# A change to a kernel

A Trainium2 kernel in raw Bass. Each change is traced through the code before it is run; then its result is given, and at the end why.

## The inputs

From the reference program:

~~~python
kernel_name = 'mk_gnn_preln_d1_gnn_r32_8821ce'
_drawn_inputs = setup_inputs
def setup_inputs(seed: int=0):
    np.random.seed(seed)
    _w = jnp.asarray
    def _rec_inputs():
        import jax
        import jax.numpy as jnp
        _gk = jax.random.key(seed)
        x = -0.000202 + 1 * jax.random.normal(jax.random.fold_in(_gk, 1), (50000, 128), jnp.float32)
        src = jax.random.randint(jax.random.fold_in(_gk, 2), (25000,), 0, 50000, jnp.int32)
        dst = jnp.minimum((50000 * jax.random.uniform(jax.random.fold_in(_gk, 3), (25000,)) ** 2.0).astype(jnp.int32), 49999)
        _o = jnp.argsort(dst, stable=True)
        src = src[_o]
        dst = dst[_o]
        edge_attr_32 = 0.000196303 + 1.00016 * jax.random.normal(jax.random.fold_in(_gk, 11), (25000, 32), jnp.float32)
        return (x, src, dst, edge_attr_32)
    x, src, dst, edge_attr_32 = _rec_inputs()
    def _L0_gnn_setup():
        import jax, jax.numpy as jnp
        import numpy as np
        N = 50000
        E = 25000
        NODE_DIM = 128
        EDGE_DIM = 32
        HIDDEN = 128
        def _linear_params(key, fan_in, fan_out):
            kw, kb = jax.random.split(key)
            bound = 1.0 / np.sqrt(fan_in)
            W = jax.random.uniform(kw, (fan_in, fan_out), minval=-bound, maxval=bound, dtype=jnp.float32)
            b = jax.random.uniform(kb, (fan_out,), minval=-bound, maxval=bound, dtype=jnp.float32)
            return (W, b)
        key = jax.random.key(seed)
        ks = jax.random.split(key, 7)
        h = jax.random.normal(ks[0], (N, NODE_DIM), dtype=jnp.float32)
        edge_index = jax.random.randint(ks[1], (2, E), 0, N, dtype=jnp.int64)
        edge_attr = jax.random.normal(ks[2], (E, EDGE_DIM), dtype=jnp.float32)
        Wm1, bm1 = _linear_params(ks[3], 2 * NODE_DIM + EDGE_DIM, HIDDEN)
        Wm2, bm2 = _linear_params(ks[4], HIDDEN, HIDDEN)
        Wu1, bu1 = _linear_params(ks[5], NODE_DIM + HIDDEN, HIDDEN)
        Wu2, bu2 = _linear_params(ks[6], HIDDEN, NODE_DIM)
        return {'h': h, 'edge_attr': edge_attr, 'Wm1': Wm1, 'bm1': bm1, 'Wm2': Wm2, 'bm2': bm2, 'Wu1': Wu1, 'bu1': bu1, 'Wu2': Wu2, 'bu2': bu2, 'edge_index': edge_index}
    _L0_gnn_all = _L0_gnn_setup()
    _L0_gnn_in = {k: v for k, v in _L0_gnn_all.items() if k in ('Wm1', 'bm1', 'Wm2', 'bm2', 'Wu1', 'bu1', 'Wu2', 'bu2')}
    del _L0_gnn_all
    return {'x': x, 'src': src, 'dst': dst, 'edge_attr_32': edge_attr_32, 'L0_gnn_Wm1': _L0_gnn_in['Wm1'], 'L0_gnn_bm1': _L0_gnn_in['bm1'], 'L0_gnn_Wm2': _L0_gnn_in['Wm2'], 'L0_gnn_bm2': _L0_gnn_in['bm2'], 'L0_gnn_Wu1': _L0_gnn_in['Wu1'], 'L0_gnn_bu1': _L0_gnn_in['bu1'], 'L0_gnn_Wu2': _L0_gnn_in['Wu2'], 'L0_gnn_bu2': _L0_gnn_in['bu2']}
def setup_inputs(seed=0):
    import zlib
    import numpy as np
    out = dict(_drawn_inputs(seed))
    spreads = {}
    factors = {'edge_attr_32': 8.0,
     'L0_gnn_Wm1': 6.792,
     'L0_gnn_bm1': 25.389,
     'L0_gnn_Wm2': 4.96,
     'L0_gnn_bm2': 33.164,
     'L0_gnn_bu1': 6.228,
     'L0_gnn_bu2': 4.107}
    for name, (base, spread) in spreads.items():
        noise = np.random.default_rng([zlib.crc32(name.encode()), seed]).standard_normal(out[name].shape)
        drawn = base * np.exp(spread * noise) if base else spread * noise
        out[name] = jnp.asarray(drawn.astype(out[name].dtype))
    for name, factor in factors.items():
        out[name] = (out[name] * factor).astype(out[name].dtype)
    return out
~~~

## The kernel

This version passes the check below. Parts that the changes do not touch are left out, as marked.

~~~python
from contextlib import ExitStack
import numpy as np
import concourse.bass as bass
from concourse import mybir
F32 = mybir.dt.float32
F32R = mybir.dt.float32r
I32 = mybir.dt.int32
ALU = mybir.AluOpType
ACT = mybir.ActivationFunctionType
AX_X = mybir.AxisListType.X
P = 128
N, E, D, DE = 50000, 25000, 128, 32
W = 4 * P
STEPS = -(-E // W)
ET = 4 * STEPS
SPARE = 3
GROUPS = -(-N // W)
LAST = N - W
NEW = (GROUPS - 1) * W
EPS = 1e-5
STAT = 12
TABLE = 18
assert GROUPS == 2 * STEPS and (NEW - LAST) % 4 == 0
def run_steps(eng, total, first, last, unroll, body):
    first, last = -(-first // unroll) * unroll, last // unroll * unroll
    for s in range(first):
        body(s, s % unroll, s // unroll)
    with eng.Fori(first // unroll, last // unroll) as use:
        for slot in range(unroll):
            body(use * unroll + slot, slot, use)
    for s in range(last, total):
        body(s, s % unroll, s // unroll)
def at_least(s, k):
    return not isinstance(s, int) or s >= k
def below(s, k):
    return not isinstance(s, int) or s < k
def build(nc, x, ends, dst_rows, dst_cols, edge_t, wm1, bm1, wm2, bm2, wu1, bu1, wu2, bu2, out):
    with ExitStack() as ctx:
        def sb(name, shape, dt=F32, on=ctx):
            return on.enter_context(nc.sbuf_tensor(name, shape, dt))
        def ps(name, shape, dt=F32):
            return ctx.enter_context(nc.psum_tensor(name, shape, dt))
        def sem(name):
            return ctx.enter_context(nc.semaphore(name))
        ht_d = nc.dram_tensor("ht_scratch", (GROUPS, P, W), F32).ap()
        xh_d = nc.dram_tensor("xh_scratch", (GROUPS, P, W), F32).ap()
        ext_d = nc.dram_tensor("extremes_scratch", (2, ET), F32).ap()
        rng_d = nc.dram_tensor("ranges_scratch", (GROUPS, 2), I32).ap()
        w_src, w_dst, w_msg = sb("w_src", [P, D]), sb("w_dst", [P, D]), sb("w_msg", [P, D])
        w_edge = sb("w_edge", [DE, D])
        w_uh, w_ua, w_out = sb("w_uh", [P, D]), sb("w_ua", [P, D]), sb("w_out", [P, D])
        b_m1, b_m2, b_u1 = sb("b_m1", [P, 1]), sb("b_m2", [P, 1]), sb("b_u1", [P, 1])
        b_out = sb("b_out", [P, W])
# ... lines 54 to 58 left out
        ht_i, xh_i = sb("ht_i", [P, 4, W]), sb("xh_i", [P, 4, W])
        banks = [ps(f"bank{i}", [P, W]) for i in range(8)]
# ... lines 61 to 70 left out
        s_sd = sem("sd_ready")
        s_zv = sem("z_by_vector")
        s_za = sem("z_by_scalar")
        s_xh = sem("xh_ready")
        s_tr = sem("transposed")
        s_ht = sem("ht_ready")
        s_m1, s_m2, s_msg = sem("m1_summed"), sem("m2_summed"), sem("msg_summed")
        s_m1t, s_m2t, s_msgs = sem("m1t_ready"), sem("m2t_ready"), sem("msgs_ready")
        s_sto = [sem(f"scratch_stored{i}") for i in range(2)]
        s_ldh = [sem(f"ht_loaded{i}") for i in range(4)]
        s_ldx = [sem(f"xh_loaded{i}") for i in range(4)]
        s_hot, s_hot_x = sem("onehots_ready"), sem("more_onehots_ready")
        s_hi, s_hi_x = sem("high_parts_ready"), sem("more_high_parts_ready")
        s_lo, s_lo_x = sem("low_parts_ready"), sem("more_low_parts_ready")
        s_used = [sem(f"further_tiles_used{i}") for i in range(2)]
        s_agg = sem("u_summed")
        s_ut = sem("u_ready")
        s_xb = sem("xh_biased")
        s_o = sem("out_summed")
        s_fin = sem("out_ready")
        s_out = [sem(f"out_stored{i}") for i in range(4)]
        def load_group(sp, g, slot):
            sp.dma_start(ht_i[:, slot, :], ht_d[g]).then_inc(s_ldh[slot], 16)
            sp.dma_start(xh_i[:, slot, :], xh_d[g]).then_inc(s_ldx[slot], 16)
        with ExitStack() as one:
            ident = sb("ident", [P, P], on=one)
            ends_all = sb("ends_all", [P, STEPS, 8], I32, on=one)
            ends_now = sb("ends_now", [P, 4, 8], I32, on=one)
            dst_i = sb("dst_i", [P, ET + SPARE], I32, on=one)
            minus_i = sb("minus_i", [P, GROUPS], I32, on=one)
# ... lines 101 to 115 left out
            ht = sb("ht", [P, 2, 4, W], on=one)
# ... lines 117 to 121 left out
            spare = zn[:, 1, :, :].rearrange("p t d -> p (t d)")[0:GROUPS]
            reaches, hit = spare[:, 0:ET], spare[:, ET:2 * ET]
            ahead, behind = spare[:, 2 * ET:3 * ET], spare[:, 3 * ET:4 * ET]
            rows_f = xh_o[0:ET // 2, 0, 0, 0:2 * P].rearrange("q (k e) -> q k e", k=2)
            node_i = xh_o[:, 0, 1, :].bitcast(I32)
            up_i, down_i = xh_o[:, 1, 0, 0:ET].bitcast(I32), xh_o[:, 1, 0, ET:2 * ET].bitcast(I32)
            p_tr, (p_m1, p_m2, p_msg) = banks[0:4], banks[4:7]
            def sync_1(sp):
                sp.dma_start(ends_all[:], ends).then_inc(s_idx, 16)
                sp.dma_start(rows_i[:], dst_rows).then_inc(s_ext, 16)
                def load_nodes(s, slot):
                    if below(s, STEPS - 1):
                        sp.dma_start(xn[:, slot].rearrange("p (h j) d -> p h (j d)", h=2),
                                     x[bass.ds(s * 2 * W, 2 * W), :].rearrange("(h p j) d -> p h (j d)", h=2, p=P)
                                     ).then_inc(s_xn[slot], 16)
                    else:
                        for h, row in enumerate((s * 2 * W, LAST)):
                            sp.dma_start(xn[:, slot, 4 * h:4 * h + 4],
                                         x[row:row + W, :].rearrange("(p j) d -> p j d", p=P)).then_inc(s_xn[slot], 16)
                    sp.dma_start(edge[:, slot], edge_t[:, bass.ds(s * W, W)]).then_inc(s_xn[slot], 16)
                load_nodes(0, 0)
                sp.dma_start(dst_i[:], dst_cols).then_inc(s_ext, 16)
                sp.dma_start(b_m1[:], bm1).then_inc(s_w, 16)
                sp.dma_start(b_m2[:], bm2).then_inc(s_w, 16)
                sp.dma_start(b_u1[:], bu1).then_inc(s_w, 16)
                sp.wait_ge(s_pre, 3)
                for a in range(2):
                    sp.dma_start(ext_d[a].rearrange("(q k) -> q k", k=2), ext[:, a, :]).then_inc(s_ext, 16)
                load_nodes(1, 1)
                sp.wait_ge(s_ext, 64)
                for a in range(2):
                    sp.dma_start(ext_all[:, a, :], ext_d[a].partition_broadcast(P)).then_inc(s_ext, 16)
                for to, of in ((w_src, wm1[0:D]), (w_dst, wm1[D:2 * D]), (w_edge, wm1[2 * D:2 * D + DE]), (w_msg, wm2),
                               (w_ua, wu1[D:2 * D])):
                    sp.dma_start(to[:], of).then_inc(s_w, 16)
                load_nodes(2, 2)
                load_nodes(3, 3)
                for to, of in ((w_uh, wu1[0:D]), (w_out, wu2), (b_out, bu2)):
                    sp.dma_start(to[:], of).then_inc(s_w, 16)
                sp.wait_ge(s_pre, TABLE)
                sp.dma_start(rng_d, rng_i[:]).then_inc(s_rng, 16)
                sp.wait_ge(s_rng, 16)
                sp.dma_start(ranges[:], rng_d.rearrange("(o g) c -> o (g c)", o=1)).then_inc(s_rng, 16)
                def body(s, slot, use):
                    if below(s, STEPS) and at_least(s, 4):
                        sp.wait_ge(s_xh, 2 * (s - 3))
                        sp.wait_ge(s_m1, s - 3)
                        load_nodes(s, slot)
                    if at_least(s, 3):
                        to, half = bass.ds(2 * (s - 3), 2), (slot + 1) % 2
                        sp.wait_ge(s_ht, 4 * (s - 2))
                        sp.dma_start(ht_d[to].rearrange("g p f -> p g f"), ht[:, half, 2:4]).then_inc(s_sto[half], 16)
                        sp.wait_ge(s_xh, 2 * (s - 2))
                        sp.dma_start(xh_d[to].rearrange("g p f -> p g f"), xh_o[:, half]).then_inc(s_sto[half], 16)
                run_steps(sp, STEPS + 3, 4, STEPS - 1, 4, body)
                for g in range(4):
                    load_group(sp, g, g)
                sp.wait_ge(s_rng, 32)
                for half in range(2):
                    sp.wait_ge(s_sto[half], 32 * ((STEPS + 1 - half) // 2))
            def gpsimd_1(pool):
                pool.iota(base_i[:], [[0, 1]], base=0, channel_multiplier=W).then_inc(s_cst, 1)
                pool.iota(up_i, [[1, ET]], base=1, channel_multiplier=0).then_inc(s_cst, 1)
                pool.iota(down_i, [[-1, ET]], base=ET, channel_multiplier=0).then_inc(s_cst, 1)
                pool.iota(node_i, [[1, 4], [4, P]], base=0, channel_multiplier=0).then_inc(s_cst, 1)
                pool.iota(minus_i[:], [[-W, GROUPS]], base=0, channel_multiplier=0).then_inc(s_cst, 1)
                pool.memset(ident[:], 0.0).then_inc(s_cst, 1)
                pool.memset(msgs[:, ET:, :], 0.0).then_inc(s_cst, 1)
                pool.wait_ge(s_idx, 16)
                pool.tensor_copy(ends_now[:, 0], ends_all[:, 0, :]).then_inc(s_cp, 1)
                def body(s, slot, use):
                    pool.wait_ge(s_cp, s + 1)
                    if at_least(s, 4):
                        pool.wait_ge(s_tr, 4 * (s - 3) - 2)
                    if below(s, STEPS - 1):
                        if at_least(s, 3):
                            pool.wait_ge(s_xg[(slot + 1) % 4], 128 * use + (128 if slot == 3 else 0))
                        pool.tensor_copy(ends_now[:, (slot + 1) % 4], ends_all[:, s + 1, :]).then_inc(s_cp, 1)
                    for t in range(8):
                        pool.indirect_dma_start(
                            xg[:, slot, t, :], None, x,
                            bass.IndirectOffsetOnAxis(ap=ends_now[:, slot, t:t + 1], axis=0)).then_inc(s_xg[slot], 16)
                    if not at_least(s, 1):
                        pool.wait_ge(s_cst, 6)
                        pool.affine_select(out=ident[:], in_=ident[:], compare_op=ALU.not_equal, fill=1.0, base=0,
                                           pattern=[[-1, P]], channel_multiplier=1).then_inc(s_cst, 1)
# ... lines 208 to 235 left out
            VECTOR_TILES = 9
            def vector_1(dve):
                steps = [0]
                def did(ins, wait=True):
                    steps[0] += 1
                    ins.then_inc(s_pre, 1)
                    if wait:
                        dve.wait_ge(s_pre, steps[0])
                start_table(dve, did)
                def stat_of_nodes(s, slot, t):
                    dve.bn_stats(bn[:, slot % 2, 8 + t, :], xn[:, slot, t, :])
                def stat_of_ends(s, slot, use):
                    dve.wait_ge(s_xg[slot], 128 * use + 128)
                    for t in range(8):
                        ins = dve.bn_stats(bn[:, slot % 2, t, :], xg[:, slot, t, :])
                    ins.then_inc(s_stat, 1)
                def statistics(s, slot, between):
                    half = slot % 2
# ... lines 254 to 261 left out
                    dve.scalar_tensor_tensor(out=sq[:], in0=diff[:], scalar=0.25, in1=diff[:], op0=ALU.mult,
                                             op1=ALU.mult).then_inc(s_stat, 1)
                    dve.tensor_scalar(mean[:, half], pair[:, :, 0], 0.5, None, ALU.mult).then_inc(s_stat, 1)
                    between(1)
                    dve.wait_ge(s_stat, STAT * s + 5)
                    dve.scalar_tensor_tensor(out=var[:], in0=pair[:, :, 1], scalar=1.0 / D, in1=sq[:], op0=ALU.mult,
                                             op1=ALU.add).then_inc(s_stat, 1)
                    between(2)
                    dve.wait_ge(s_stat, STAT * s + 6)
                    dve.tensor_scalar(veps[:], var[:], EPS, None, ALU.add).then_inc(s_stat, 1)
                    for i in range(3, 6):
                        between(i)
# ... lines 274 to 290 left out
                def x_plus_h(s, slot, h):
                    half = slot % 2
                    dve.scalar_tensor_tensor(
                        out=xh_o[:, half, h, :].rearrange("p (j d) -> p j d", j=4), in0=zn[:, half, 4 * h:4 * h + 4, :],
                        scalar=0.0, in1=xn[:, slot, 4 * h:4 * h + 4, :], op0=ALU.max, op1=ALU.add).then_inc(s_xh, 1)
                def normalise(s, slot):
                    if at_least(s, 2):
                        dve.wait_ge(s_tr, 4 * (s - 1))
                        dve.wait_ge(s_xh, 2 * (s - 1))
                    for t in range(VECTOR_TILES):
                        if t < 8:
                            of = to = xg[:, slot, t, :]
                        else:
                            of, to = xn[:, slot, t - 8, :], zn[:, slot % 2, t - 8, :]
                        ins = dve.tensor_scalar(to, of, mean[:, slot % 2, t:t + 1], rstd[:, slot % 2, t:t + 1],
                                                ALU.subtract, ALU.mult)
                        if t in (3, 7, VECTOR_TILES - 1):
                            ins.then_inc(s_zv, 1)
                def body(s, slot, use):
                    prev, prev2 = (slot - 1) % 4, (slot - 2) % 4
                    if below(s, STEPS):
                        dve.wait_ge(s_xn[slot], 32 * use + 32 + (0 if below(s, STEPS - 1) else 16))
                    def between(i):
                        if i < 8 and below(s, STEPS):
                            stat_of_nodes(s, slot, i)
                        if i == 8 and at_least(s, 2):
                            dve.wait_ge(s_za, 2 * (s - 1))
                            dve.wait_ge(s_zv, 3 * (s - 1))
                            if at_least(s, 4):
                                dve.wait_ge(s_sto[slot % 2], 64 * use + (32 if slot >= 2 else 0) - 32)
                        if i >= 8 and at_least(s, 2):
                            x_plus_h(s - 2, prev2, i - 8)
                    if at_least(s, 1) and below(s, STEPS + 1):
                        statistics(s - 1, prev, between)
                        normalise(s - 1, prev)
                    else:
                        for i in range(10):
                            between(i)
                    if not at_least(s, 1):
                        finish_table(dve, did)
                        assert steps[0] == TABLE
                    if below(s, STEPS):
                        stat_of_ends(s, slot, use)
                run_steps(dve, STEPS + 2, 4, STEPS - 1, 4, body)
            def scalar_1(act):
                act.wait_ge(s_w, 16 * 11)
                def body(s, slot, use):
                    has_norm, has_msg = at_least(s, 1) and below(s, STEPS + 1), at_least(s, 2)
                    prev = (slot - 1) % 4
                    def normalise(tiles):
                        for t in tiles:
                            ins = act.activation(zn[:, prev % 2, t - 8, :], xn[:, prev, t - 8, :], ACT.Identity,
                                                 bias=shift[:, prev % 2, t:t + 1], scale=rstd[:, prev % 2, t:t + 1])
                        ins.then_inc(s_za, 1)
                    def relu(qs):
                        for q in qs:
                            act.wait_ge(s_tr, 4 * (s - 1) + q + 1)
                            act.activation(ht[:, prev % 2, q, :], p_tr[q][:], ACT.Relu).then_inc(s_ht, 1)
                    if has_norm:
                        act.wait_ge(s_stat, STAT * (s - 1) + 7)
                        act.activation(sd[:], veps[:], ACT.Sqrt).then_inc(s_sd, 1)
                    if has_msg:
                        act.wait_ge(s_m1, s - 1)
                        act.activation(m1t[:], p_m1[:], ACT.Relu, bias=b_m1[:]).then_inc(s_m1t, 1)
                    if has_norm:
                        act.wait_ge(s_stat, STAT * (s - 1) + 12)
                        normalise(range(VECTOR_TILES, 12))
                    if has_msg:
                        act.wait_ge(s_m2, s - 1)
                        act.activation(m2t[:], p_m2[:], ACT.Relu, bias=b_m2[:]).then_inc(s_m2t, 1)
                    if has_norm:
                        normalise(range(12, 16))
                    if has_norm:
                        if at_least(s, 3):
                            act.wait_ge(s_sto[prev % 2], 64 * use + (-32, 0, 0, 32)[slot])
                        relu(range(2))
                    if has_msg:
                        act.wait_ge(s_msg, s - 1)
                        act.activation(msgs[:, bass.ds(4 * (s - 2), 4), :], p_msg[:].rearrange("p (j d) -> p j d", j=4),
                                       ACT.Copy).then_inc(s_msgs, 1)
                    if has_norm:
                        relu(range(2, 4))
                run_steps(act, STEPS + 2, 4, STEPS - 1, 4, body)
            def tensor_1(pe):
                pe.wait_ge(s_w, 16 * 11)
                pe.wait_ge(s_cst, 8)
                def transposes(s, slot, qs):
                    for q in qs:
                        pe.wait_ge(s_zv, 3 * s + min(q, 2) + 1)
                        if q >= 2:
                            pe.wait_ge(s_za, 2 * s + q - 1)
                        if at_least(s, 1):
                            pe.wait_ge(s_ht, 4 * (s - 1) + q + 1)
                        for j in range(4):
                            of = xg[:, slot, 4 * q + j, :] if q < 2 else zn[:, slot % 2, 4 * (q - 2) + j, :]
                            ins = pe.transpose(p_tr[q][:, j * P:(j + 1) * P], of, ident[:])
                        ins.then_inc(s_tr, 1)
                def messages(s, slot, use, part):
                    if part == 0:
                        pe.wait_ge(s_ht, 4 * s + 2)
                        pe.wait_ge(s_xn[slot], 32 * use + 32 + (0 if below(s, STEPS - 1) else 16))
                        if at_least(s, 1):
                            pe.wait_ge(s_m1t, s)
                        pe.matmul(p_m1[:], w_src[:], ht[:, slot % 2, 0, :], start=True, stop=False)
                        pe.matmul(p_m1[:], w_dst[:], ht[:, slot % 2, 1, :], start=False, stop=False)
                        pe.matmul(p_m1[:], w_edge[:], edge[:, slot, :], start=False, stop=True).then_inc(s_m1, 1)
                    if part == 1:
                        pe.wait_ge(s_m1t, s + 1)
                        pe.matmul(p_m2[:], w_msg[:], m1t[:], start=True, stop=True).then_inc(s_m2, 1)
                    if part == 2:
                        pe.wait_ge(s_m2t, s + 1)
                        if at_least(s, 1):
                            pe.wait_ge(s_msgs, s)
                        for j in range(4):
                            ins = pe.matmul(p_msg[:, j * D:(j + 1) * D], m2t[:, j * P:(j + 1) * P], w_ua[:],
                                            start=True, stop=True)
                        ins.then_inc(s_msg, 1)
                def body(s, slot, use):
                    prev, prev2 = (slot - 1) % 4, (slot - 2) % 4
                    for part, qs in enumerate(((), (0, 1), (2, 3))):
                        if at_least(s, 2):
                            messages(s - 2, prev2, use - (slot < 2), part)
                        if at_least(s, 1) and below(s, STEPS + 1):
                            transposes(s - 1, prev, qs)
                run_steps(pe, STEPS + 2, 4, STEPS - 1, 4, body)
# ... lines 416 to 418 left out
                block.vector(vector_1)
                block.scalar(scalar_1)
                block.tensor(tensor_1)
        with ExitStack() as two:
            hot = sb("hot", [P, 10, W], F32R, on=two)
            high, low = sb("high", [P, 10, D], F32R, on=two), sb("low", [P, 10, D], F32R, on=two)
            u_t = sb("u_t", [P, 2, W], on=two)
            out_o = sb("out_o", [P, 4, W], on=two)
            p_agg, p_out = banks[0:2], banks[2:4]
            def sync_2(sp):
                def store(g, slot):
                    sp.wait_ge(s_fin, g + 1)
                    if below(g, GROUPS - 1):
                        rows, of = out[bass.ds(g * W, W), :], out_o[:, slot, :]
                    else:
                        rows, of = out[NEW:N, :], out_o[(NEW - LAST) // 4:P, slot, :]
                    sp.dma_start(rows.rearrange("(p j) d -> p (j d)", j=4), of).then_inc(s_out[slot], 16)
                def body(g, slot, use):
                    if below(g, GROUPS) and at_least(g, 4):
                        sp.wait_ge(s_fin, g - 3)
                        load_group(sp, g, slot)
                    if at_least(g, 4):
                        store(g - 4, slot)
                run_steps(sp, GROUPS + 4, 4, GROUPS, 4, body)
                for slot in range(4):
                    sp.wait_ge(s_out[slot], 16 * len(range(slot, GROUPS, 4)))
            class EdgeTiles:
                def __init__(self, eng, name):
                    self.eng = eng
                    self.regs = [eng.alloc_register(f"{name}_range{i}") for i in range(2)]
                    self.count = eng.alloc_register(f"{name}_count")
                    eng.reg_mov(self.count, 0)
                    self.in_pair = [eng.alloc_register(f"{name}_in_pair{i}") for i in range(2)]
                    for count in self.in_pair:
                        eng.reg_mov(count, 1)
                def up_to(self):
                    self.eng.reg_add(self.count, self.count, 1)
                    return self.eng.snap(self.count, min_val=1, max_val=GROUPS * ET)
                def wait_for_slot(self, pair):
                    count = self.in_pair[pair]
                    self.eng.wait_ge(s_used[pair], self.eng.snap(count, min_val=1, max_val=GROUPS * ET))
                    self.eng.reg_add(count, count, 1)
                def visit(self, g, par, regular, more):
                    eng = self.eng
                    eng.load(self.regs, ranges[0:1, bass.ds(g * 2, 2)])
                    lo = eng.snap(self.regs[0], min_val=0, max_val=ET - 2)
                    hi = eng.snap(self.regs[1], min_val=2, max_val=ET)
                    regular(lo, 2 * par, 0)
                    with eng.If(hi > lo + 2):
                        more(lo + 2, 4 + par, None)
                    with eng.If(hi > lo + 3):
                        with eng.Fori(lo + 3, hi, 4) as k:
                            more(k, 6, 0)
                            more(k + 1, 7, 0)
                            with eng.If(hi > k + 2):
                                more(k + 2, 8, 1)
                                more(k + 3, 9, 1)
                    regular(lo + 1, 2 * par + 1, 1)
            def gpsimd_2(pool):
                tiles = EdgeTiles(pool, "pool")
                def body(g, slot, use):
                    def part(k, at):
                        return pool.tensor_tensor(low[:, at, :], msgs[:, k, :], high[:, at, :].bitcast(F32), ALU.subtract)
                    def regular(k, at, n):
                        pool.wait_ge(s_hi, 2 * g + n + 1)
                        part(k, at).then_inc(s_lo, 1)
                    def more(k, at, pair):
                        pool.wait_ge(s_hi_x, tiles.up_to())
                        part(k, at).then_inc(s_lo_x, 1)
                    tiles.visit(g, slot % 2, regular, more)
                    pool.wait_ge(s_ldx[slot], 16 * use + 16)
                    pool.tensor_tensor(xh_i[:, slot, :], xh_i[:, slot, :], b_out[:], ALU.add).then_inc(s_xb, 1)
                run_steps(pool, GROUPS, 4, GROUPS, 4, body)
            def vector_2(dve):
                tiles = EdgeTiles(dve, "dve")
                def onehots(g, slot):
                    def onehot(k, at):
                        return dve.tensor_scalar(hot[:, at, :], node[:], dst_f[:, bass.ds(k, 1)],
                                                 minus_base[:, bass.ds(g, 1)], ALU.subtract, ALU.is_equal)
                    def regular(k, at, n):
                        onehot(k, at).then_inc(s_hot, 1)
                    def more(k, at, pair):
                        if pair is not None:
                            tiles.wait_for_slot(pair)
                        tiles.up_to()
                        onehot(k, at).then_inc(s_hot_x, 1)
                    if at_least(g, 2):
                        dve.wait_ge(s_agg, g - 1)
                    tiles.visit(g, slot % 2, regular, more)
                def finish(g, slot, use):
                    dve.wait_ge(s_o, g + 1)
                    dve.wait_ge(s_xb, g + 1)
                    if at_least(g, 4):
                        dve.wait_ge(s_out[slot], 16 * use)
                    dve.tensor_tensor(out_o[:, slot, :], p_out[slot % 2][:], xh_i[:, slot, :], ALU.add
                                      ).then_inc(s_fin, 1)
                def body(g, slot, use):
                    if below(g, GROUPS):
                        onehots(g, slot)
                    if at_least(g, 2):
                        finish(g - 2, (slot - 2) % 4, use - (slot < 2))
                run_steps(dve, GROUPS + 2, 6, GROUPS, 4, body)
            def scalar_2(act):
                tiles = EdgeTiles(act, "act")
                def high_parts(g, slot):
                    def part(k, at):
                        return act.activation(high[:, at, :], msgs[:, k, :], ACT.Copy)
                    def regular(k, at, n):
                        part(k, at).then_inc(s_hi, 1)
                    def more(k, at, pair):
                        if pair is not None:
                            tiles.wait_for_slot(pair)
                        tiles.up_to()
                        part(k, at).then_inc(s_hi_x, 1)
                    if at_least(g, 2):
                        act.wait_ge(s_agg, g - 1)
                    tiles.visit(g, slot % 2, regular, more)
                def body(g, slot, use):
                    if below(g, GROUPS):
                        high_parts(g, slot)
                    if at_least(g, 1):
                        act.wait_ge(s_agg, g)
                        if at_least(g, 3):
                            act.wait_ge(s_o, g - 2)
                        prev = (slot - 1) % 2
                        act.activation(u_t[:, prev, :], p_agg[prev][:], ACT.Relu, bias=b_u1[:]).then_inc(s_ut, 1)
                run_steps(act, GROUPS + 1, 4, GROUPS, 2, body)
            def tensor_2(pe):
                tiles = EdgeTiles(pe, "pe")
                for pair in range(2):
                    pe.matmul(p_out[0][:, 0:D], w_out[:], w_out[:], start=True, stop=True).then_inc(s_used[pair], 2)
                def sums(g, slot, use):
                    to = p_agg[slot % 2][:]
                    def add(at, stop):
                        pe.matmul(to, low[:, at, :], hot[:, at, :], start=False, stop=False, skip_group_check=True)
                        return pe.matmul(to, high[:, at, :], hot[:, at, :], start=False, stop=stop,
                                         skip_group_check=True)
                    def regular(k, at, n):
                        pe.wait_ge(s_hot, 2 * g + n + 1)
                        pe.wait_ge(s_lo, 2 * g + n + 1)
                        ins = add(at, n == 1)
                        if n == 1:
                            ins.then_inc(s_agg, 1)
                    def more(k, at, pair):
                        count = tiles.up_to()
                        pe.wait_ge(s_hot_x, count)
                        pe.wait_ge(s_lo_x, count)
                        ins = add(at, False)
                        if pair is not None:
                            ins.then_inc(s_used[pair], 1)
                    pe.wait_ge(s_ldh[slot], 16 * use + 16)
                    if at_least(g, 2):
                        pe.wait_ge(s_ut, g - 1)
                    pe.matmul(to, w_uh[:], ht_i[:, slot, :], start=True, stop=False, skip_group_check=True)
                    tiles.visit(g, slot % 2, regular, more)
                def body(g, slot, use):
                    if at_least(g, 2):
                        half = slot % 2
                        pe.wait_ge(s_ut, g - 1)
                        if at_least(g, 4):
                            pe.wait_ge(s_fin, g - 3)
                        for j in range(4):
                            ins = pe.matmul(p_out[half][:, j * D:(j + 1) * D], u_t[:, half, j * P:(j + 1) * P],
                                            w_out[:], start=True, stop=True)
                        ins.then_inc(s_o, 1)
                    if below(g, GROUPS):
                        sums(g, slot, use)
                run_steps(pe, GROUPS + 2, 4, GROUPS, 4, body)
            with nc.Block() as block:
                block.sync(sync_2)
                block.gpsimd(gpsimd_2)
                block.vector(vector_2)
                block.scalar(scalar_2)
                block.tensor(tensor_2)
def kernel(**inputs):
# ... lines 594 to 598 left out
    both = np.stack([np.pad(a, (0, pad)).reshape(STEPS, 4, P) for a in (src, dst)], 1)
# ... lines 600 to 603 left out
    def get(name):
        return np.asarray(inputs["L0_gnn_" + name])
# ... lines 606 to 613 left out
    args = [nc.dram_tensor(k, v.shape, mybir.dt.from_np(v.dtype), kind="ExternalInput").ap() for k, v in arrays.items()]
    out = nc.dram_tensor("out", (N, D), F32, kind="ExternalOutput").ap()
# ... lines 616 to 618 left out
~~~

## The check

Each version is built for the chip and then run in the instruction-level simulator with its race detector on. The run must end, and the outputs must be finite and agree with the reference within bounds. A version can fail by a data race, a semaphore race, a deadlock, NaN or inf, wrong values, a read of memory that it has not written, or a refusal by the build. The simulator fills memory that was never written with NaN and refuses most reads of bytes that still belong to an earlier tile.

## Change 1, to the kernel above

~~~diff
--- before.py
+++ after.py
@@ -74,6 +74,7 @@
         s_xh = sem("xh_ready")
         s_tr = sem("transposed")
         s_ht = sem("ht_ready")
+        s_hus, s_hu = sem("wh_summed"), sem("wh_ready")
         s_m1, s_m2, s_msg = sem("m1_summed"), sem("m2_summed"), sem("msg_summed")
         s_m1t, s_m2t, s_msgs = sem("m1t_ready"), sem("m2t_ready"), sem("msgs_ready")
         s_sto = [sem(f"scratch_stored{i}") for i in range(2)]
@@ -84,13 +85,16 @@
         s_lo, s_lo_x = sem("low_parts_ready"), sem("more_low_parts_ready")
         s_used = [sem(f"further_tiles_used{i}") for i in range(2)]
         s_agg = sem("u_summed")
+        s_sum, s_pre_u = sem("edge_sums_copied"), sem("pre_u_ready")
         s_ut = sem("u_ready")
         s_xb = sem("xh_biased")
+        s_sel, s_bias, s_bias_lo = sem("row_sel_steps"), sem("bias_rows_made"), sem("bias_low_made")
         s_o = sem("out_summed")
         s_fin = sem("out_ready")
         s_out = [sem(f"out_stored{i}") for i in range(4)]
-        def load_group(sp, g, slot):
+        def load_h(sp, g, slot):
             sp.dma_start(ht_i[:, slot, :], ht_d[g]).then_inc(s_ldh[slot], 16)
+        def load_xh(sp, g, slot):
             sp.dma_start(xh_i[:, slot, :], xh_d[g]).then_inc(s_ldx[slot], 16)
         with ExitStack() as one:
             ident = sb("ident", [P, P], on=one)
@@ -125,7 +129,7 @@
             rows_f = xh_o[0:ET // 2, 0, 0, 0:2 * P].rearrange("q (k e) -> q k e", k=2)
             node_i = xh_o[:, 0, 1, :].bitcast(I32)
             up_i, down_i = xh_o[:, 1, 0, 0:ET].bitcast(I32), xh_o[:, 1, 0, ET:2 * ET].bitcast(I32)
-            p_tr, (p_m1, p_m2, p_msg) = banks[0:4], banks[4:7]
+            p_tr, (p_m1, p_m2, p_msg, p_hu) = banks[0:4], banks[4:8]
             def sync_1(sp):
                 sp.dma_start(ends_all[:], ends).then_inc(s_idx, 16)
                 sp.dma_start(rows_i[:], dst_rows).then_inc(s_ext, 16)
@@ -170,12 +174,14 @@
                     if at_least(s, 3):
                         to, half = bass.ds(2 * (s - 3), 2), (slot + 1) % 2
                         sp.wait_ge(s_ht, 4 * (s - 2))
+                        sp.wait_ge(s_hu, s - 2)
                         sp.dma_start(ht_d[to].rearrange("g p f -> p g f"), ht[:, half, 2:4]).then_inc(s_sto[half], 16)
                         sp.wait_ge(s_xh, 2 * (s - 2))
                         sp.dma_start(xh_d[to].rearrange("g p f -> p g f"), xh_o[:, half]).then_inc(s_sto[half], 16)
                 run_steps(sp, STEPS + 3, 4, STEPS - 1, 4, body)
                 for g in range(4):
-                    load_group(sp, g, g)
+                    load_h(sp, g, g)
+                    load_xh(sp, g, g)
                 sp.wait_ge(s_rng, 32)
                 for half in range(2):
                     sp.wait_ge(s_sto[half], 32 * ((STEPS + 1 - half) // 2))
@@ -335,7 +341,8 @@
             def scalar_1(act):
                 act.wait_ge(s_w, 16 * 11)
                 def body(s, slot, use):
-                    has_norm, has_msg = at_least(s, 1) and below(s, STEPS + 1), at_least(s, 2)
+                    has_norm = at_least(s, 1) and below(s, STEPS + 1)
+                    has_msg = at_least(s, 2) and below(s, STEPS + 2)
                     prev = (slot - 1) % 4
                     def normalise(tiles):
                         for t in tiles:
@@ -349,6 +356,9 @@
                     if has_norm:
                         act.wait_ge(s_stat, STAT * (s - 1) + 7)
                         act.activation(sd[:], veps[:], ACT.Sqrt).then_inc(s_sd, 1)
+                    if at_least(s, 3):
+                        act.wait_ge(s_hus, s - 2)
+                        act.activation(ht[:, (slot - 3) % 2, 2, :], p_hu[:], ACT.Copy).then_inc(s_hu, 1)
                     if has_msg:
                         act.wait_ge(s_m1, s - 1)
                         act.activation(m1t[:], p_m1[:], ACT.Relu, bias=b_m1[:]).then_inc(s_m1t, 1)
@@ -361,16 +371,16 @@
                     if has_norm:
                         normalise(range(12, 16))
                     if has_norm:
-                        if at_least(s, 3):
-                            act.wait_ge(s_sto[prev % 2], 64 * use + (-32, 0, 0, 32)[slot])
                         relu(range(2))
                     if has_msg:
                         act.wait_ge(s_msg, s - 1)
                         act.activation(msgs[:, bass.ds(4 * (s - 2), 4), :], p_msg[:].rearrange("p (j d) -> p j d", j=4),
                                        ACT.Copy).then_inc(s_msgs, 1)
                     if has_norm:
+                        if at_least(s, 3):
+                            act.wait_ge(s_sto[prev % 2], 64 * use + (-32, 0, 0, 32)[slot])
                         relu(range(2, 4))
-                run_steps(act, STEPS + 2, 4, STEPS - 1, 4, body)
+                run_steps(act, STEPS + 3, 4, STEPS - 1, 4, body)
             def tensor_1(pe):
                 pe.wait_ge(s_w, 16 * 11)
                 pe.wait_ge(s_cst, 8)
@@ -394,6 +404,10 @@
                         pe.matmul(p_m1[:], w_src[:], ht[:, slot % 2, 0, :], start=True, stop=False)
                         pe.matmul(p_m1[:], w_dst[:], ht[:, slot % 2, 1, :], start=False, stop=False)
                         pe.matmul(p_m1[:], w_edge[:], edge[:, slot, :], start=False, stop=True).then_inc(s_m1, 1)
+                        pe.wait_ge(s_ht, 4 * s + 3)
+                        if at_least(s, 1):
+                            pe.wait_ge(s_hu, s)
+                        pe.matmul(p_hu[:], w_uh[:], ht[:, slot % 2, 2, :], start=True, stop=True).then_inc(s_hus, 1)
                     if part == 1:
                         pe.wait_ge(s_m1t, s + 1)
                         pe.matmul(p_m2[:], w_msg[:], m1t[:], start=True, stop=True).then_inc(s_m2, 1)
@@ -422,7 +436,10 @@
         with ExitStack() as two:
             hot = sb("hot", [P, 10, W], F32R, on=two)
             high, low = sb("high", [P, 10, D], F32R, on=two), sb("low", [P, 10, D], F32R, on=two)
+            pre_u = sb("pre_u", [P, W], on=two)
             u_t = sb("u_t", [P, 2, W], on=two)
+            bias_rows, row_sel = sb("bias_rows", [P, W], F32R, on=two), sb("row_sel", [P, P], F32R, on=two)
+            row_sel_f = sb("row_sel_f", [P, P], on=two)
             out_o = sb("out_o", [P, 4, W], on=two)
             p_agg, p_out = banks[0:2], banks[2:4]
             def sync_2(sp):
@@ -434,9 +451,14 @@
                         rows, of = out[NEW:N, :], out_o[(NEW - LAST) // 4:P, slot, :]
                     sp.dma_start(rows.rearrange("(p j) d -> p (j d)", j=4), of).then_inc(s_out[slot], 16)
                 def body(g, slot, use):
+                    if at_least(g, 3) and below(g, GROUPS - 1):
+                        sp.wait_ge(s_agg, g - 2)
+                        if slot % 2 == 1:
+                            sp.wait_ge(s_pre_u, 2 * use + slot // 2)
+                        load_h(sp, g + 1, (slot + 1) % 4)
                     if below(g, GROUPS) and at_least(g, 4):
                         sp.wait_ge(s_fin, g - 3)
-                        load_group(sp, g, slot)
+                        load_xh(sp, g, slot)
                     if at_least(g, 4):
                         store(g - 4, slot)
                 run_steps(sp, GROUPS + 4, 4, GROUPS, 4, body)
@@ -476,7 +498,14 @@
                     regular(lo + 1, 2 * par + 1, 1)
             def gpsimd_2(pool):
                 tiles = EdgeTiles(pool, "pool")
-                def body(g, slot, use):
+                pool.memset(row_sel_f[:], 0.0).then_inc(s_sel, 1)
+                pool.wait_ge(s_sel, 1)
+                pool.memset(row_sel_f[0:1], 1.0).then_inc(s_sel, 1)
+                pool.memset(row_sel_f[P // 2:P // 2 + 1], 1.0).then_inc(s_sel, 1)
+                pool.wait_ge(s_bias, 1)
+                pool.tensor_tensor(bias_rows[P // 2:P], b_out[P // 2:P], bias_rows[P // 2:P].bitcast(F32), ALU.subtract
+                                   ).then_inc(s_bias_lo, 1)
+                def low_parts(g, slot):
                     def part(k, at):
                         return pool.tensor_tensor(low[:, at, :], msgs[:, k, :], high[:, at, :].bitcast(F32), ALU.subtract)
                     def regular(k, at, n):
@@ -486,9 +515,18 @@
                         pool.wait_ge(s_hi_x, tiles.up_to())
                         part(k, at).then_inc(s_lo_x, 1)
                     tiles.visit(g, slot % 2, regular, more)
-                    pool.wait_ge(s_ldx[slot], 16 * use + 16)
-                    pool.tensor_tensor(xh_i[:, slot, :], xh_i[:, slot, :], b_out[:], ALU.add).then_inc(s_xb, 1)
-                run_steps(pool, GROUPS, 4, GROUPS, 4, body)
+                def body(g, slot, use):
+                    if below(g, GROUPS):
+                        low_parts(g, slot)
+                    prev = (slot - 1) % 4
+                    if slot % 2 == 1:
+                        pool.wait_ge(s_sum, 2 * use + slot // 2 + 1)
+                        pool.wait_ge(s_ldh[prev], 16 * use + 16)
+                        pool.tensor_tensor(pre_u[:], pre_u[:], ht_i[:, prev, :], ALU.add).then_inc(s_pre_u, 1)
+                    elif at_least(g, 2):
+                        pool.wait_ge(s_ldx[prev], 16 * (use - (slot < 1)) + 16)
+                        pool.tensor_tensor(xh_i[:, prev, :], xh_i[:, prev, :], b_out[:], ALU.add).then_inc(s_xb, 1)
+                run_steps(pool, GROUPS + 1, 4, GROUPS, 4, body)
             def vector_2(dve):
                 tiles = EdgeTiles(dve, "dve")
                 def onehots(g, slot):
@@ -505,9 +543,12 @@
                     if at_least(g, 2):
                         dve.wait_ge(s_agg, g - 1)
                     tiles.visit(g, slot % 2, regular, more)
-                def finish(g, slot, use):
+                def finish(g, slot, use, odd_before):
                     dve.wait_ge(s_o, g + 1)
-                    dve.wait_ge(s_xb, g + 1)
+                    if slot % 2 == 1:
+                        dve.wait_ge(s_xb, odd_before + 1)
+                    else:
+                        dve.wait_ge(s_ldx[slot], 16 * use + 16)
                     if at_least(g, 4):
                         dve.wait_ge(s_out[slot], 16 * use)
                     dve.tensor_tensor(out_o[:, slot, :], p_out[slot % 2][:], xh_i[:, slot, :], ALU.add
@@ -515,9 +556,9 @@
                 def body(g, slot, use):
                     if below(g, GROUPS):
                         onehots(g, slot)
-                    if at_least(g, 2):
-                        finish(g - 2, (slot - 2) % 4, use - (slot < 2))
-                run_steps(dve, GROUPS + 2, 6, GROUPS, 4, body)
+                    if at_least(g, 3):
+                        finish(g - 3, (slot - 3) % 4, use - (slot < 3), 2 * use + slot // 2 - 2)
+                run_steps(dve, GROUPS + 3, 8, GROUPS, 4, body)
             def scalar_2(act):
                 tiles = EdgeTiles(act, "act")
                 def high_parts(g, slot):
@@ -533,15 +574,26 @@
                     if at_least(g, 2):
                         act.wait_ge(s_agg, g - 1)
                     tiles.visit(g, slot % 2, regular, more)
+                act.activation(bias_rows[:], b_out[:], ACT.Copy).then_inc(s_bias, 1)
+                act.wait_ge(s_sel, 3)
+                act.activation(row_sel[:], row_sel_f[:], ACT.Copy).then_inc(s_bias, 1)
+                def u_of(g, half, of):
+                    if at_least(g, 2):
+                        act.wait_ge(s_o, g - 1)
+                    act.activation(u_t[:, half, :], of, ACT.Relu, bias=b_u1[:]).then_inc(s_ut, 1)
                 def body(g, slot, use):
                     if below(g, GROUPS):
                         high_parts(g, slot)
-                    if at_least(g, 1):
+                    if slot == 1:
                         act.wait_ge(s_agg, g)
                         if at_least(g, 3):
-                            act.wait_ge(s_o, g - 2)
-                        prev = (slot - 1) % 2
-                        act.activation(u_t[:, prev, :], p_agg[prev][:], ACT.Relu, bias=b_u1[:]).then_inc(s_ut, 1)
+                            act.wait_ge(s_ut, g - 2)
+                        act.activation(pre_u[:], p_agg[0][:], ACT.Copy).then_inc(s_sum, 1)
+                    elif at_least(g, 2):
+                        act.wait_ge(s_pre_u, use)
+                        u_of(g - 2, 0, pre_u[:])
+                        act.wait_ge(s_agg, g)
+                        u_of(g - 1, 1, p_agg[1][:])
                 run_steps(act, GROUPS + 1, 4, GROUPS, 2, body)
             def tensor_2(pe):
                 tiles = EdgeTiles(pe, "pe")
@@ -549,14 +601,15 @@
                     pe.matmul(p_out[0][:, 0:D], w_out[:], w_out[:], start=True, stop=True).then_inc(s_used[pair], 2)
                 def sums(g, slot, use):
                     to = p_agg[slot % 2][:]
-                    def add(at, stop):
-                        pe.matmul(to, low[:, at, :], hot[:, at, :], start=False, stop=False, skip_group_check=True)
+                    even = slot % 2 == 0
+                    def add(at, stop, start=False):
+                        pe.matmul(to, low[:, at, :], hot[:, at, :], start=start, stop=False, skip_group_check=True)
                         return pe.matmul(to, high[:, at, :], hot[:, at, :], start=False, stop=stop,
                                          skip_group_check=True)
                     def regular(k, at, n):
                         pe.wait_ge(s_hot, 2 * g + n + 1)
                         pe.wait_ge(s_lo, 2 * g + n + 1)
-                        ins = add(at, n == 1)
+                        ins = add(at, n == 1, n == 0 and even)
                         if n == 1:
                             ins.then_inc(s_agg, 1)
                     def more(k, at, pair):
@@ -566,24 +619,36 @@
                         ins = add(at, False)
                         if pair is not None:
                             ins.then_inc(s_used[pair], 1)
-                    pe.wait_ge(s_ldh[slot], 16 * use + 16)
+                    if even:
+                        if at_least(g, 2):
+                            pe.wait_ge(s_sum, 2 * use + slot // 2)
+                    else:
+                        pe.wait_ge(s_ldh[slot], 16 * use + 16)
+                        if at_least(g, 2):
+                            pe.wait_ge(s_ut, g - 1)
+                        pe.matmul(to, w_uh[:], ht_i[:, slot, :], start=True, stop=False, skip_group_check=True)
+                    tiles.visit(g, slot % 2, regular, more)
+                def outs(g, half):
+                    pe.wait_ge(s_ut, g + 1)
                     if at_least(g, 2):
-                        pe.wait_ge(s_ut, g - 1)
-                    pe.matmul(to, w_uh[:], ht_i[:, slot, :], start=True, stop=False, skip_group_check=True)
-                    tiles.visit(g, slot % 2, regular, more)
+                        pe.wait_ge(s_fin, g - 1)
+                    even = half == 0
+                    if even:
+                        if not at_least(g, 1):
+                            pe.wait_ge(s_bias, 2)
+                            pe.wait_ge(s_bias_lo, 1)
+                        pe.matmul(p_out[half][:], row_sel[:], bias_rows[:], start=True, stop=False,
+                                  skip_group_check=True)
+                    for j in range(4):
+                        ins = pe.matmul(p_out[half][:, j * D:(j + 1) * D], u_t[:, half, j * P:(j + 1) * P],
+                                        w_out[:], start=not even, stop=True, skip_group_check=True)
+                    ins.then_inc(s_o, 1)
                 def body(g, slot, use):
-                    if at_least(g, 2):
-                        half = slot % 2
-                        pe.wait_ge(s_ut, g - 1)
-                        if at_least(g, 4):
-                            pe.wait_ge(s_fin, g - 3)
-                        for j in range(4):
-                            ins = pe.matmul(p_out[half][:, j * D:(j + 1) * D], u_t[:, half, j * P:(j + 1) * P],
-                                            w_out[:], start=True, stop=True)
-                        ins.then_inc(s_o, 1)
+                    if at_least(g, 3):
+                        outs(g - 3, (slot - 3) % 2)
                     if below(g, GROUPS):
                         sums(g, slot, use)
-                run_steps(pe, GROUPS + 2, 4, GROUPS, 4, body)
+                run_steps(pe, GROUPS + 3, 4, GROUPS, 4, body)
             with nc.Block() as block:
                 block.sync(sync_2)
                 block.gpsimd(gpsimd_2)
~~~

### Trace

1. The diff, hunk by hunk.
- New semaphores `s_hus`, `s_hu`, `s_sum`, `s_pre_u`, `s_sel`, `s_bias`, `s_bias_lo`; `load_group` splits into `load_h`, `load_xh`.
- `p_hu` takes bank 7.
- `sync_1`: waits `s_hu` before storing `ht[:, half, 2:4]`.
- `scalar_1`: copies `p_hu` into `ht[:, (slot - 3) % 2, 2, :]`; the `s_sto` wait moves before `relu(range(2, 4))`; one more step.
- `tensor_1`: matmul of `w_uh` with `ht[..., 2, :]` into `p_hu`.
- New SBUF `pre_u`, `bias_rows`, `row_sel`, `row_sel_f`.
- `sync_2`: `load_h` one group ahead, with new waits.
- `gpsimd_2`: builds `row_sel_f` and the low bias rows; adds `ht_i` to `pre_u` for even groups, `b_out` to `xh_i` for odd groups.
- `vector_2`: `finish` lags three groups.
- `scalar_2`: copies bias tiles, copies `p_agg[0]` to `pre_u`, runs `u_of` in pairs.
- `tensor_2`: even groups start `p_agg[0]` at the first edge matmul; `outs` seeds even groups with bias.

STEPS = 49, GROUPS = 98. `finish_table`, `statistics`, `kernel` and some allocations are partly left out.

2. Is `p_hu` guarded both ways? TensorE step S handles s = S−2: it waits `s_ht >= 4*s+3` (the q=2 relu of s, from ScalarE body s+1) and `s_hu >= s` (copy s−1 has left bank 7). ScalarE body S copies index S−3 after `s_hus >= S−2`. Body 3: half 0, index 0, waits 1. Body 51: index 48, half 0, waits 49, the last matmul. The copy overwrites the matmul's own input only after `s_hus` says the matmul finished.

3. Does phase one cycle? ScalarE body S needs TensorE step S−1 part 0, which needs the relus of ScalarE body S−2 and the copy of body S−1. SP step s waits `s_hu >= s−2` from ScalarE body s. ScalarE body S waits for the store of index S−3 from SP step S, which needs the copy earlier in body S, and `s_xh >= 2(S−2)` from VectorE body S−1. Body 3: `64*0 + 32` on `s_sto[0]`, the two stores of index 0. Every need points backward.

4. Is the moved `s_sto` wait still needed by `relu(range(2))`? The store reads only `ht[:, half, 2:4]`, and q=0,1 write `ht[:, half, 0:2]`. Those are read by the `p_m1` matmuls of index S−3, which ScalarE saw complete through `s_m1 >= S−1`. The q=2 relu overwrites the copy's bytes after the store, and the store came after `s_hu`.

5. `ht_i` reuse. SP body g loads group g+1 over group g−3. For even g the old group is odd, read by TensorE, covered by `s_agg >= g−2`. For odd g the old group is even, read by GpSimd: g=3 waits `s_pre_u >= 1` (group 0); g=5 has use 1, slot 1, waits 2 (group 2); g=95 has use 23, slot 3, waits 47 (group 92). The last load is group 97 at g=96. GpSimd body 5 waits `s_ldh[0] >= 32`, group 4's load. `s_ldh[0]` cannot pass 16 before SP sees `s_pre_u >= 1`, so the waits have one meaning.

6. `pre_u` chain. With unroll 2, ScalarE body g odd copies group g−1 after `s_agg >= g`; for g=3 it waits `s_ut >= 1`, the `u_of(0)` read of `pre_u`, which followed GpSimd's add. GpSimd body 1 waits `s_sum >= 1`, body 97 waits 48+0+1 = 49. ScalarE body 2 waits `s_pre_u >= 1`, body 98 waits 49. The counts meet.

7. `p_agg`. Even g=2 waits `s_sum >= 1`, g=4 waits 2: bank 0 was copied. The first `add` has `start=True` over all 512 columns and 128 partitions, and `regular(lo, ..., 0)` always runs first. Odd g=3 waits `s_ut >= 2`, the `u_of(1)` read of bank 1.

8. Does phase two cycle? TensorE body g runs `outs(g−3)` needing `s_ut >= g−2` and `s_fin >= g−4`. ScalarE body g (even) needs `s_o >= g−3` and `g−2`, from TensorE bodies g−1 and g. `outs` precedes `sums` in body g and needs `u_of(g−3)` from ScalarE body g−2. `finish(g−5)` runs in VectorE body g−2 and needs TensorE body g−2. For odd groups it needs `s_xb`: `finish(1)` in body 4 has `odd_before` = 0, waits 1 from GpSimd body 2; `finish(97)` in body 100 waits 49 from GpSimd body 98. SP body 4 waits `s_fin >= 1` from VectorE body 3, and the load of `ht` group 4, issued in SP body 3, is ahead of it. TensorE body 5 needs group 5's load from SP body 4, issued before that `s_fin` wait. No cycle appears.

9. `xh_i` reuse. `load_xh(g)` waits `s_fin >= g−3`, the finish of group g−4, which for odd groups followed `s_xb`. Even `finish` waits `s_ldx[slot] >= 16*use+16`: body 7, group 4, slot 0, use 1, value 32. Correct.

10. `bias_rows`. ScalarE writes all 128 partitions and raises `s_bias` to 1. GpSimd waits 1, then rewrites partitions 64..127 in place with the remainder; each core keeps its own partitions. Could the second increment meet that wait instead? Both come from ScalarE, whose queue the Trainium skill's "PSUM — Partial Sum Buffer" gives as strict FIFO, and engine-attached increments fire on completion, so the value 1 belongs to the bias copy. TensorE waits `s_bias >= 2` and `s_bias_lo >= 1`.

11. `row_sel_f`. The zero memset completes before the two ones (`wait_ge(s_sel, 1)`); those start at partitions 0 and 64 and are disjoint; ScalarE waits for 3. `row_sel.T @ bias_rows` gives row 0 plus row 64, high plus low, which is the bias if `b_out` has equal rows; the passing code adds `b_out[:]` to every node row, which requires that. The F32R operands are written as F32R by ScalarE and GpSimd.

12. `p_out[0]` accumulation. The bias matmul has `start=True` over the whole bank and sets all bits; the four `start=False` matmuls add on disjoint columns. That matches the rule in the Trainium skill's "PSUM — Partial Sum Buffer": add where the bit is set. The group mixes an F32R matmul with F32 ones and has four `stop=True`; the Trainium skill says the last flag has no effect, and does not say how the builder treats the mix. `skip_group_check=True` is set on all five.

13. Space. Growth is 2+2+0.5+0.5 = 5 KiB per partition in phase two. The phase-two pool is 20+10+4+8 = 42 KiB before it, while phase one printed `ht` alone at 16 KiB plus unprinted tiles; the total cannot be formed. The new tiles may lie on phase-one bytes, and each is written before its first read (steps 6, 10, 11).

14. Weighing. No printed line leads to a race, cycle or wrong sum. The riskiest new access is ScalarE's copy into `ht[..., 2, :]`, closed by `act.wait_ge(s_hus, s - 2)` before it and `sp.wait_ge(s_hu, s - 2)` after it. Residual risk lies in the builder's view of the mixed group and in space. The forecast is a pass.

Verdict before the run: it passes the check (chance of passing: 72 in 100).

### Result

The version failed with a data race.

~~~text
RaceCondition: Serialization hazard (Pool instruction with Q7 core 0 reading SBUF partitions 64-79 then Pool instruction with Q7 core 4 reading SBUF partitions 64-79): the earlier instruction is Pool instruction #458 and engine Pool is only synchronized with Pool instructions through #457 when the current instruction issues; two Q7 cores both reading, or both writing, the same 16 SBUF partitions at the same time can corrupt data and hang the Pool engine (seen on trn2 hardware). Make the Pool engine wait for the earlier instruction's completion before it issues the current one.
Earlier instruction:
I-2263 :  PL TensorTensor wait:S[bias_rows_made]>=1 out=[dt.float32r@bias_rows_set+32768:[[512, 64], [1, 512]]] in=[dt.float32@b_out_set+32768:[[512, 64], [1, 512]], dt.float32@bias_rows_set+32768:[[512, 64], [1, 512]]] op=AluOpType.subtract  update:S[bias_low_made]++1
Current instruction:
I-2270 :  PL TensorTensor out=[dt.float32r@low_set:[[1280, 128], [1, 128]]] in=[dt.float32@msgs_set:R[Pool_tmp_2275][[25472, 128], [1, 128]], dt.float32@high_set:[[1280, 128], [1, 128]]] op=AluOpType.subtract  update:S[low_parts_ready]++1
~~~

## Trying a fix

The message names Pool instruction #458, the `tensor_tensor` on `bias_rows[P // 2:P]`, and a later `tensor_tensor` of `low_parts` on all 128 partitions. Q7 cores are counted from the operand's start partition, so core 0 reads partitions 64-79 in the first and core 4 reads them in the second. Step 10's claim that each core keeps its own partitions fails here. The only waits between them, such as `s_hi`, end at ScalarE, which never waits for `s_bias_lo`; through `s_sel` they cover Pool only up to #457. The new half-height instruction set this off. Pool must wait for its completion before anything that starts at partition 0 with full height, and one wait right behind it covers `low_parts`, `pre_u` and `xh_i`. The one-row memset at partition 64 is already covered by `s_sel >= 3` ahead of the first `s_hi`.

~~~diff
--- before.py
+++ after.py
@@ -506,4 +506,5 @@
                 pool.tensor_tensor(bias_rows[P // 2:P], b_out[P // 2:P], bias_rows[P // 2:P].bitcast(F32), ALU.subtract
                                    ).then_inc(s_bias_lo, 1)
+                pool.wait_ge(s_bias_lo, 1)
                 def low_parts(g, slot):
                     def part(k, at):
~~~

`s_bias_lo` rises exactly once, on completion of the partition 64-127 subtraction, so the new wait holds every full-height Pool instruction until core 0 has left partitions 64-79. That subtraction needs only the first `s_bias` increment, which ScalarE raises without waiting for Pool, so no cycle appears. TensorE's wait for the same count is unaffected. The remaining risk is a fault hidden behind this early stop, in the mixed `p_out[0]` group or the lagged loops; the recounted semaphore values all meet. Chance of passing: 86 in 100.

The patched version passed the check.

The pass confirms that one wait behind the subtract closes the reported hazard, and the check found no further fault behind it; the patched version was not run on a chip. The patch cures the fault and keeps the whole change. It gives up the overlap of the subtract with Pool's first `low_parts` work. The forecast's "every full-height Pool instruction" is too wide: `pool.memset(row_sel_f[:], 0.0)` runs before the wait, so it holds only the later ones.

## Why change 1 failed

The deciding rule is the message's: two Q7 cores must not both read, or both write, the same 16 partitions at once, even when the tensors differ. The Trainium skill's "GPSIMD Engine Reference" says consecutive Pool instructions are no barrier between cores. Before the change, every Pool tensor instruction in `gpsimd_2` covered all 128 partitions from 0, so the mapping of cores to partitions never shifted. The message reports harm on trn2 hardware.

The trace in hindsight. Step 10 went wrong at "each core keeps its own partitions". It assumed that the core-to-partition map stays fixed for an operand starting at partition 64, and closed on that. It followed the waits into the subtract and TensorE's wait after it, but never looked at the next Pool instruction.

The printed code showed the shift: the subtract and the memset on `row_sel_f[P // 2:P // 2 + 1]` are the only Pool instructions in `gpsimd_2` that start away from partition 0.

Step 11 closed the two memsets as "disjoint", a test of bytes that says nothing of cores. Step 8 places `u_of(g−3)` in ScalarE body g−2, true for even g only; for odd g it is body g−1, still earlier. Step 14's "No printed line leads to a race, cycle or wrong sum" is false for the same reason as step 10, and it ranked the wrong access as riskiest.

To carry over. When the operands of two GpSimd compute instructions start at different partitions, count the Q7 cores from each start. If two different cores then both read, or both write, the same 16 partitions, check that Pool waits for the earlier instruction's completion, by its own semaphore, through another engine's or by an explicit drain, before it issues the later one, even when the two touch different tensors. The check is due both before and after the instruction that a change adds.
